# A change to a kernel

A Trainium2 kernel in raw Bass. Each change is traced through the code before it is run; then its result is given, and at the end why.

## The inputs

From the reference program:

~~~python
kernel_name = 'mk_gnn_resnorm_d4_gnn_r8_47f09b'
~~~

The reference program's inputs, by name, type and shape:

~~~text
x: float32 [6250, 128]
src: int32 [100000]
dst: int32 [100000]
edge_attr_64: float32 [100000, 64]
edge_weight: float32 [100000]
L0_gnn_w1: float32 [128, 128]
L0_gnn_b1: float32 [128]
L0_gnn_w2: float32 [128, 128]
L0_gnn_b2: float32 [128]
L1_gnn_hyperedge_weight: float32 [2500]
L1_gnn_W: float32 [128, 128]
L1_gnn_b: float32 [128]
L3_gnn_Wh_w: float32 [64, 128]
L3_gnn_Wh_b: float32 [128]
L3_gnn_Wn_w: float32 [256, 128]
L3_gnn_Wn_b: float32 [128]
L3_gnn_w_e: float32 [128, 1]
L3_gnn_ft_w: float32 [128, 128]
L3_gnn_ft_b: float32 [128]
~~~

## The kernel

This version passes the check below. Parts that the changes do not touch are left out, as marked.

~~~python
import concourse.bass as bass
from concourse import mybir
from contextlib import ExitStack, contextmanager
FP32 = mybir.dt.float32
BF16 = mybir.dt.bfloat16
I32 = mybir.dt.int32
ALU = mybir.AluOpType
ACT = mybir.ActivationFunctionType
AX = mybir.AxisListType
P = 128
N, D = 6250, 128
E, DE = 100000, 64
M = 2500
NB = -(-N // P)
NP = NB * P
U = 16
HALF = U // 2
NI = -(-E // (P * U))
NT = NI * U
FULL = E // P
REST = E - FULL * P
CH = -(-NT // P)
WIN = P
PARK = NP
AW = NP + WIN
U3 = 32
BT = -(-(FULL + 1 + NB) // U3) * U3
ROW = DE + 4
MB = -(-M // P)
MH = M - (MB - 1) * P
# ... lines 31 to 34 left out
G = 4
RG = U // G
NG = NT // G
META = 4
assert NT % G == 0 and BT % META == 0
assert Q3 == 2 * G and U3 // G % RG == 0
assert NI == NB
class Names:
    pass
@contextmanager
def phase(nc, name, semaphores):
    made, S = [], {}
    for s in semaphores.split():
        base, _, n = s.partition("*")
        got = [nc.alloc_semaphore(f"{name}_{base}{k if n else ''}") for k in range(int(n or 1))]
        made += got
        S[base] = got if n else got[0]
    with nc.Block() as block:
        yield S, block
    nc.clear_and_free_semaphores(made)
    nc.all_engine_barrier()
def hold(eng, sem, value):
    eng.wait_ge(sem, value)
    eng.nop(nofuse=True)
def chain(eng, sem):
    count = [0]
    def step(ins):
        count[0] += 1
# ... lines 63 to 71 stand in the diff
    nat = m.scratch
    w3 = CH * P
    natI = [nat[:, k * w3:(k + 1) * w3].bitcast(I32).rearrange("p (c e) -> p c e", e=P) for k in range(2)]
    natF = [nat[:, (2 + k) * w3:(3 + k) * w3].rearrange("p (c e) -> p c e", e=P) for k in range(3)]
    with phase(nc, "prepare", "filled loaded_edges loaded_x loaded_w iota dve hw_row consts nat transposed evacuated "
                              "diag replicated rep_used span_ready wT wT_used prefilled fill hist_ready "
                              "hist_used degree root scaled stored") as (S, block):
        FT = (CH - 1) * P
        LT = FULL - FT
        @block.sync
        def _(sp):
            sp.wait_ge(S["filled"], 6)
            for k, e in enumerate((a.src, a.dst)):
                sp.dma_start(natI[k][:, 0:CH - 1, :], e[0:FT * P].rearrange("(c p e) -> p c e", p=P, e=P)).then_inc(S["loaded_edges"], 16)
                sp.dma_start(natI[k][0:LT, CH - 1, :], e[FT * P:FULL * P].rearrange("(p e) -> p e", e=P)).then_inc(S["loaded_edges"], 16)
                sp.dma_start(natI[k][LT:LT + 1, CH - 1, 0:REST], e[FULL * P:E].rearrange("(p e) -> p e", p=1)).then_inc(S["loaded_edges"], 16)
# ... lines 88 to 103 left out
            sp.dma_start(m.hwn[:, 0:MB - 1], a.hw[0:(MB - 1) * P].rearrange("(b p) -> p b", p=P)).then_inc(S["loaded_w"], 16)
            sp.dma_start(m.hwn[0:MH, MB - 1:MB], a.hw[(MB - 1) * P:M].rearrange("(p o) -> p o", o=1)).then_inc(S["loaded_w"], 16)
# ... lines 106 to 115 left out
        def _(act):
            act.dma_start(m.side[:, 0:M], a.hw.rearrange("(o n) -> o n", o=1).broadcast_to([P, M])).then_inc(S["hw_row"], 16)
# ... lines 118 to 124 left out
        def _(pool):
            nc.gpsimd.iota(m.iotaI[:, :], pattern=[[1, P]], base=0, channel_multiplier=0).then_inc(S["iota"], 1)
            nc.gpsimd.iota(m.pidxI[:, :], pattern=[[0, 1]], base=0, channel_multiplier=1).then_inc(S["iota"], 1)
            nc.gpsimd.iota(m.tI[:, :], pattern=[[1, BT]], base=0, channel_multiplier=0).then_inc(S["iota"], 1)
# ... lines 129 to 134 left out
        def _(v):
# ... lines 136 to 143 left out
            step(V.memset(m.ones[:, :], 1.0))
            step(V.memset(m.zerob[:, :], 0.0))
            step(V.memset(m.zerof[:, :], 0.0))
            step(V.memset(m.src[:, NT:], 0.0))
            v.wait_ge(S["iota"], 3)
            step(V.tensor_copy(m.iota[:, :], m.iotaI[:, :]))
            step(V.tensor_copy(m.iotab[:, :], m.iotaI[:, :]))
            step(V.tensor_copy(m.pidx[:, :], m.pidxI[:, :]))
            step(V.tensor_scalar(m.ident[:, :], m.iota[:, :], m.pidx[:, 0:1], None, ALU.is_equal))
            step(V.tensor_copy(m.identb[:, :], m.ident[:, :]))
            V.tensor_scalar(m.tri[:, :], m.iota[:, :], m.pidx[:, 0:1], None, ALU.is_gt).then_inc(S["consts"], 1)
# ... lines 155 to 158 left out
            step(V.tensor_reduce(m.tmin[:, :], natF[1], AX.X, ALU.min))
            real = natI[0].bitcast(FP32)
            step(V.scalar_tensor_tensor(real, natF[1], PAD, natF[1], ALU.is_lt, ALU.mult))
            step(V.tensor_reduce(m.tmax[:, :], real, AX.X, ALU.max))
            V.tensor_scalar(m.tmin[:, :], m.tmin[:, :], float(PARK), None, ALU.min).then_inc(S["span_ready"], 1)
            v.wait_ge(S["span_ready"], 1)
            for n in range(3 * CH):
                k, c = n // CH, n % CH
                w = min(P, NT - c * P)
                v.wait_ge(S["transposed"], n + 1)
                V.tensor_copy((m.src, m.dst, m.ew)[k][:, c * P:c * P + w], m.ps[:, n % 4, 0:w]).then_inc(S["evacuated"], 1)
            for n in range(2 * CH):
                c, top = n // 2, n % 2
                w = min(P, NT - c * P)
                if n >= 2:
                    v.wait_ge(S["replicated"], n - 1)
                V.tensor_scalar(m.oh[:, n % 2, :], m.ident[:, :], (m.tmin, m.tmax)[top][:, c:c + 1], None, ALU.mult).then_inc(S["diag"], 1)
                v.wait_ge(S["replicated"], n + 1)
                four = m.ps[:, n % 4, 0:w].rearrange("p (t g) -> p t g", g=G)
                V.tensor_reduce((m.gstart, m.glast)[top][:, c * (P // G):c * (P // G) + w // G], four, AX.X,
                                (ALU.min, ALU.max)[top]).then_inc(S["rep_used"], 1)
            v.wait_ge(S["rep_used"], 2 * CH)
            step(V.tensor_tensor(m.glast[0:1, :], m.glast[0:1, :], m.gstart[0:1, :], ALU.subtract))
            step(V.tensor_reduce(m.small[0:1, 0:1], m.glast[0:1, :], AX.X, ALU.max))
# ... lines 183 to 185 left out
            row = m.tabs[0:1, 0:NG]
            step(V.tensor_copy(m.tF[:, :], m.tI[:, :]))
            step(V.tensor_scalar(row, m.gstart[0:1, :], float(M), None, ALU.is_lt))
            step(V.tensor_tensor(row, row, m.tF[0:1, 0:NG], ALU.mult))
            step(V.tensor_reduce(m.small[0:1, 1:2], row, AX.X, ALU.max))
            step(V.tensor_scalar(m.small[0:1, 1:2], m.small[0:1, 1:2], float(U // G), None, ALU.add))
            step(V.tensor_copy(m.smallI[0:1, 1:2], m.small[0:1, 1:2]))
            step(V.tensor_scalar(m.smallI[0:1, 1:2], m.smallI[0:1, 1:2], 2, None, ALU.arith_shift_right))
            for idx, hi, lo in ((m.dst, m.dhi, m.dlo), (m.src, m.shi, m.slo)):
                step(V.tensor_copy(m.wide, idx[:, 0:NT]))
                step(V.tensor_scalar(m.wide, m.wide, 7, None, ALU.arith_shift_right))
                step(V.tensor_copy(hi, m.wide))
                step(V.scalar_tensor_tensor(lo, hi, -float(P), idx[:, 0:NT], ALU.mult, ALU.add))
            step(V.memset(m.shi[:, FULL + 1:NT], 999.0))
# ... lines 200 to 202 left out
            step(V.tensor_copy(m.side[:, M:AW], m.side[:, M - 1:M].to_broadcast([P, AW - M])))
            with v.Fori(0, NI) as i:
                for h in range(2):
                    v.wait_ge(S["hist_used"], i * 2 + h + 1)
                    cols = bass.ds(i * U + h * HALF, HALF)
                    V.tensor_tensor(m.ohhi[:, h * HALF:(h + 1) * HALF, :],
                                    m.dhi[:, cols].unsqueeze(2).to_broadcast([P, HALF, NB]),
                                    m.iota[:, 0:NB].unsqueeze(1).to_broadcast([P, HALF, NB]), ALU.is_equal).then_inc(S["hist_ready"], 1)
                    for k in range(HALF):
                        V.tensor_scalar(m.ohlo[:, h * HALF + k, :], m.iotab[:, :], m.dlo[:, bass.ds(i * U + h * HALF + k, 1)],
# ... lines 213 to 219 left out
            V.tensor_tensor(m.t[:, :, :], m.x[:, :, :], m.dinv[:, :].unsqueeze(2).to_broadcast([P, NB, D]), ALU.mult).then_inc(S["scaled"], 1)
        @block.tensor
        def _(pe):
            T = nc.tensor
# ... lines 224 to 226 left out
            for n in range(3 * CH):
                k, c = n // CH, n % CH
                w = min(P, NT - c * P)
# ... lines 230 to 235 left out
            for n in range(2 * CH):
                w = min(P, NT - n // 2 * P)
                pe.wait_ge(S["diag"], n + 1)
                pe.wait_ge(S["evacuated"], 3 * CH)
                if n >= 4:
                    pe.wait_ge(S["rep_used"], n - 3)
                T.matmul(m.ps[:, n % 4, 0:w], m.ones[:, :], m.oh[:, n % 2, 0:w], start=True, stop=True).then_inc(S["replicated"], 1)
            T.matmul(m.ps[:, 7, 0:NB], m.zerob[:, :], m.zerob[:, 0:NB], start=True, stop=False)
            with pe.Fori(0, NI) as i:
                for h in range(2):
                    for k in range(HALF):
                        pe.wait_ge(S["hist_ready"], i * 2 * (HALF + 1) + h * (HALF + 1) + k + 2)
                        last = T.matmul(m.ps[:, 7, 0:NB], m.ohlo[:, h * HALF + k, :], m.ohhi[:, h * HALF + k, :],
                                        start=False, stop=False)
                    last.then_inc(S["hist_used"], 1)
# ... lines 251 to 256 stand in the diff
            if isinstance(iters, int):
                return iters
            return eng.value_load(iters, min_val=1, max_val=NI if dst_order else BT // U)
        def loops(eng, body, head=None):
            def bases(i, n, r):
                body(eng.snap(i * U), eng.snap(n), eng.snap(n * U), i, r)
            if not dst_order:
                if head:
                    head(None, None)
                with eng.Fori(0, iterations(eng)) as i:
                    bases(i, i, 0)
                return
            R, I = eng.value_load(m.smallI[0:1, 0:1], min_val=1, max_val=NB + 1), iterations(eng)
            with eng.Fori(0, R) as r:
                if head:
# ... lines 272 to 283 left out
        def _(pool):
            pool.sem_inc(S["idx_ready"], 1)
            def stage(t0, h):
                cols, here = bass.ds(t0 + HALF * h, HALF), slice(HALF * (h % 2), HALF * (h % 2) + HALF)
                nc.gpsimd.tensor_copy(m.idx[:, here], idx[:, cols]).then_inc(S["idx_ready"], 1)
            def head(r, n):
                if n is not None:
                    hold(pool, S["idx_ready"], n * 2 + r + 1)
                    hold(pool, S["used"], n * NQ + 2)
                stage(0, 0)
            def body(t0, n, nt, i, r):
                for h in range(2):
                    hold(pool, S["idx_ready"], n * 2 + r + h + 2)
                    for k in range(HALF * h, HALF * h + HALF):
                        if k == HALF * h + G:
                            hold(pool, S["used"], n * NQ + 2 * h + 4)
                            stage(t0, h + 1)
                        nc.gpsimd.indirect_dma_start(g[:, k, :], None, table,
                                                     bass.IndirectOffsetOnAxis(m.idx[:, k:k + 1], 0)).then_inc(S["landed"][k], 16)
            loops(pool, body, head)
        @block.tensor
        def _(pe):
            pe.sem_inc(S["used"], NQ)
            def body(t0, n, nt, i, r):
                for k in range(U):
                    q, e = k // G, k % G
                    if e == 0:
                        pe.wait_ge(S["onehot"], (n + r) * NQ + q + 1)
                        if dst_order:
                            pe.wait_ge(S["added"], n * NQ + q + 1)
                        else:
# ... lines 315 to 321 stand in the diff
                        last.then_inc(S["used"], 1)
            loops(pe, body)
# ... lines 324 to 332 stand in the diff
                step(V.memset(m.shift[:, :], 0.0))
                step(V.memset(off[:, NT:NT + U], 0.0))
# ... lines 335 to 341 stand in the diff
                    k = bass.ds(t0 + G * q + e, 1)
                    last = V.tensor_scalar(m.oh[:, G * q + e, :], m.iota[:, :], off[:, k], weight[:, k], ALU.is_equal, ALU.mult)
                last.then_inc(S["onehot"], 1)
            def head(r, n):
# ... lines 346 to 357 stand in the diff
                    onehots(0, q)
            def body(t0, n, nt, i, r):
                if dst_order:
                    start = window_starts(nc, mybir.EngineType.DVE, m, i * NQ, NQ)
# ... lines 362 to 376 stand in the diff
                        w = m.agg[:, bass.ds(start[G * q + e], WIN)]
                        V.tensor_tensor(w, w, m.ps[:, q, e * P:(e + 1) * P], ALU.add).then_inc(S["added"], 1)
                if side:
                    side.iteration(v, i, t0, n, nt, S)
            loops(v, body, head)
# ... lines 382 to 397 stand in the diff
                        accum_out=m.cnt[:, bass.ds(i, 1)]).then_inc(S["side"], 1)
        cols = bass.ds(t0, U)
        V.tensor_tensor(m.hwe[:, cols], m.hwe[:, cols], m.picked[:, :], ALU.add).then_inc(S["side"], 1)
        v.wait_ge(S["side"], n * 2 + 2)
# ... lines 402 to 418 stand in the diff
def bucket_starts(nc, m):
    with phase(nc, "starts", "dve cnt_in_psum ends ends_in_psum") as (S, block):
        @block.vector
        def _(v):
            V, step = nc.vector, chain(v, S["dve"])
            v.wait_ge(S["cnt_in_psum"], 2)
            step(V.tensor_copy(m.bI[:, :], m.ps[:, 0, 0:NB]))
            step(V.tensor_scalar(m.bF[:, :], m.bI[:, :], float(P - 1), None, ALU.add))
            step(V.tensor_copy(m.bI[:, :], m.bF[:, :]))
            step(V.tensor_scalar(m.bI[:, :], m.bI[:, :], 7, None, ALU.arith_shift_right))
            step(V.tensor_copy(m.bF[:, :], m.bI[:, :]))
            step(V.tensor_tensor_scan(m.ends[:, :], m.ones[:, 0:1].to_broadcast([P, NB]), m.bF[:, :], 0.0, ALU.mult, ALU.add))
            step(V.tensor_tensor(m.bF[:, :], m.ends[:, :], m.bF[:, :], ALU.subtract))
            step(V.tensor_scalar(m.bF[:, :], m.bF[:, :], float(P), -1.0, ALU.mult, ALU.add))
            step(V.tensor_tensor(m.first[:, :], m.bF[:, :], m.ps[:, 1, 0:NB], ALU.add))
            for col, u, sh in ((2, U, 4), (3, U3, 5)):
                step(V.tensor_scalar(m.small[0:1, col:col + 1], m.ends[0:1, NB - 1:NB], float(u - 1), None, ALU.add))
# ... lines 436 to 441 left out
        def _(pe):
            nc.tensor.matmul(m.ps[:, 0, 0:NB], m.ones[:, :], m.cnt[:, :], start=True, stop=True).then_inc(S["cnt_in_psum"], 1)
# ... lines 444 to 446 left out
def bucket_edges(nc, m, a):
    NQ, QT = 4, U // 4
    lo = m.gather[:, 0:U * P].rearrange("p (t n) -> p t n", n=P)
    hi = m.cumhi
    with phase(nc, "bucket", f"attr*{NQ} meta*{NQ} idx_ready scattered*{U} ready used_half weighed dve degree root started") as (S, block):
# ... lines 452 to 454 left out
        def _(sp):
            def quarter(i, q):
                t0 = 4 * q
                sp.dma_start(m.erow[:, t0:t0 + QT, 0:DE],
                             a.attr[bass.ds((i * U + t0) * P, QT * P), :].rearrange("(t p) d -> p t d", p=P)).then_inc(S["attr"][q], 16)
            for q in range(NQ):
                quarter(0, q)
            with sp.Fori(1, NI - 1) as i:
                for q in range(NQ):
                    for k in range(QT * q, QT * q + QT):
                        hold(sp, S["scattered"][k], i * 16)
                    quarter(i, q)
            i = NI - 1
            for q in range(NQ):
                for k in range(QT * q, QT * q + QT):
                    hold(sp, S["scattered"][k], i * 16)
# ... lines 471 to 477 left out
        def _(act):
            def body(i, tiles):
                for h in range(2):
# ... lines 481 to 484 left out
                    nc.scalar.copy(m.idx[:, h * HALF:(h + 1) * HALF], m.rank[:, bass.ds(i * U + h * HALF, HALF)]).then_inc(S["idx_ready"], 1)
                    for q in (2 * h, 2 * h + 1):
                        w = min(QT, tiles - q * QT)
                        c4, r4 = bass.ds(i * U + q * QT, w), m.erow[:, QT * q:QT * q + w, :]
# ... lines 489 to 498 left out
        def _(pool):
            def scatter(k, n):
                nc.gpsimd.indirect_dma_start(a.bucketed, bass.IndirectOffsetOnAxis(m.idx[0:n, k:k + 1], 0), m.erow[0:n, k, :],
                                             None).then_inc(S["scattered"][k], 16)
            with pool.Fori(0, NI - 1) as i:
                for q in range(NQ):
                    hold(pool, S["idx_ready"], i * 2 + q // 2 + 1)
                    hold(pool, S["attr"][q], i * 16 + 16)
                    hold(pool, S["meta"][q], i * 3 + 3)
# ... lines 508 to 511 left out
            for q in range(NQ):
# ... lines 513 to 519 left out
        def _(v):
            V, step = nc.vector, chain(v, S["dve"])
            v.sem_inc(S["used_half"], 2)
            with v.Fori(0, NI) as i:
                for h in range(2):
                    v.wait_ge(S["used_half"], i * 2 + h + 1)
                    cols = bass.ds(i * U + h * HALF, HALF)
                    hh = hi[:, h * HALF:(h + 1) * HALF, :]
                    V.tensor_tensor(hh, m.shi[:, cols].unsqueeze(2).to_broadcast([P, HALF, NB]),
                                    m.iota[:, 0:NB].unsqueeze(1).to_broadcast([P, HALF, NB]), ALU.is_equal).then_inc(S["weighed"], 1)
                    v.wait_ge(S["weighed"], i * 2 + h + 1)
                    V.tensor_tensor(hh, hh, m.hwe[:, cols].unsqueeze(2).to_broadcast([P, HALF, NB]), ALU.mult).then_inc(S["ready"], 1)
                    for k in range(HALF):
                        V.tensor_scalar(lo[:, h * HALF + k, :], m.iota[:, :], m.slo[:, bass.ds(i * U + h * HALF + k, 1)],
# ... lines 534 to 539 left out
        def _(pe):
            nc.tensor.matmul(m.ps[:, 7, 0:NB], m.zerof[:, :], m.zerof[:, 0:NB], start=True, stop=False).then_inc(S["started"], 1)
            with pe.Fori(0, NI) as i:
                for h in range(2):
                    for k in range(HALF):
                        pe.wait_ge(S["ready"], i * 2 * (HALF + 1) + h * (HALF + 1) + k + 2)
                        last = nc.tensor.matmul(m.ps[:, 7, 0:NB], lo[:, h * HALF + k, :], hi[:, h * HALF + k, :],
                                                start=False, stop=False)
                    last.then_inc(S["used_half"], 1)
# ... lines 549 to 551 left out
def bcast(cols):
    return cols.unsqueeze(2).to_broadcast([P, cols.shape[1], D])
def agg_blocks(nc, m, name, blocks, ub, rhs, use, after, store, clear=True, extra=None):
    slots = m.gather[:, 0:ub * P].rearrange("p (j n) -> p j n", n=P)
    with phase(nc, name, "slot in_psum emptied dve done stored cleared") as (S, block):
        @block.scalar
        def _(act):
            with act.Fori(0, blocks // ub) as i:
                for j in range(ub):
                    act.wait_ge(S["in_psum"], i * ub + j + 1)
                    nc.scalar.copy(slots[:, j, :], m.agg[:, bass.ds((i * ub + j) * P, P)]).then_inc(S["slot"], 1)
# ... lines 563 to 596 left out
def row_blocks(nc, m, name, rows, rhs, width, use, before, after, hidden=None):
    v3 = lambda k: m.gather[:, k * UB * P:(k + 1) * UB * P].rearrange("p (j n) -> p j n", n=P)
    row, col, hid = v3(0), v3(1), v3(2)
    with phase(nc, name, "rows_ok row turned col hid_psum hid out emptied_t emptied_h emptied dve") as (S, block):
# ... lines 601 to 603 left out
        def _(act):
            act.wait_ge(S["rows_ok"], 1)
            with act.Fori(0, NB // UB) as i:
                for j in range(UB):
                    act.wait_ge(S["turned"], i * UB + j + 1)
                    nc.scalar.copy(row[:, j, :], rows[:, bass.ds(i * UB + j, 1), :].rearrange("p o d -> p (o d)")).then_inc(S["row"], 1)
# ... lines 610 to 652 left out
def layernorm(nc, m, name, store, before=None, after=None):
    sq = m.gather[:, 0:NB * D].rearrange("p (b d) -> p b d", d=D)
    halves = (slice(0, NB // 2), slice(NB // 2, NB))
    with phase(nc, name, "dve centered squared var root done stored") as (S, block):
        @block.vector
        def _(v):
# ... lines 659 to 662 left out
            step(V.tensor_reduce(mean, m.x[:, :, :], AX.X, ALU.add))
            step(V.tensor_scalar(mean, mean, 1.0 / D, None, ALU.mult))
            for h in halves:
                V.tensor_tensor(m.x[:, h, :], m.x[:, h, :], bcast(mean[:, h]), ALU.subtract).then_inc(S["centered"], 1)
            for k, h in enumerate(halves):
                v.wait_ge(S["squared"], k + 1)
                step(V.tensor_reduce(rstd[:, h], sq[:, h, :], AX.X, ALU.add))
            V.tensor_scalar(rstd[:, :], rstd[:, :], 1.0 / D, 1e-5, ALU.mult, ALU.add).then_inc(S["var"], 1)
# ... lines 671 to 673 left out
            step(V.tensor_tensor(m.x[:, :, :], m.x[:, :, :], bcast(rstd[:, :]), ALU.mult))
# ... lines 675 to 691 left out
def windows_of_buckets(nc, m):
    with phase(nc, "windows", "dve cmp in_psum") as (S, block):
        @block.vector
        def _(v):
            V, step = nc.vector, chain(v, S["dve"])
            V.tensor_scalar(m.tabs[0:NB, :], m.tF[0:NB, :], m.endp[0:NB, 0:1], None, ALU.is_ge).then_inc(S["cmp"], 1)
            v.wait_ge(S["in_psum"], 2)
            for k in range(2):
                step(V.tensor_scalar(m.start[:, k * (BT // 2):(k + 1) * (BT // 2)], m.ps[:, k, 0:BT // 2], float(P), None, ALU.mult))
# ... lines 701 to 708 left out
            step(V.tensor_scalar(m.start[:, 0:BT], m.dst[:, 0:BT], float(M - 1), None, ALU.min))
        @block.tensor
        def _(pe):
            pe.wait_ge(S["cmp"], 1)
            for k in range(2):
                nc.tensor.matmul(m.ps[:, k, 0:BT // 2], m.ones[0:NB, :], m.tabs[0:NB, k * (BT // 2):(k + 1) * (BT // 2)],
                                 start=True, stop=True).then_inc(S["in_psum"], 1)
def attend(nc, m, a):
    J = U3 // G
    C = U3 // Q3
# ... lines 719 to 722 left out
    with phase(nc, "attend", f"rows*{RG} landed*{J} idx_ready used now turned copied onehot hidden summed scored "
                             "max_in max_turned max_new max_spread max_set negated expd z weights added masked fell distance reset") as (S, block):
# ... lines 725 to 736 left out
        def _(sp):
            def body(i, slots, exists):
                n0 = snap(sp, i * J)
                for s in slots:
                    if not (isinstance(i, int) and s < RG):
                        hold(sp, S["turned"], n0 + (s - RG + 1))
                    k = s % RG * G
                    sp.dma_start(attr[:, k:k + G, :],
                                 a.bucketed[bass.ds((i * U3 + s * G) * P, G * P), 0:DE].rearrange("(t p) d -> p t d", p=P)).then_inc(S["rows"][s % RG], 16)
            run(sp, body, 0)
        @block.gpsimd
        def _(pool):
            def body(i, slots, exists):
                n0 = snap(pool, i * J)
                for s in slots:
                    hold(pool, S["idx_ready"], n0 + (s + 1))
                    if not isinstance(i, int):
                        hold(pool, S["used"], n0 + (s - J + 1))
                    for k in range(G * s, G * s + G):
                        nc.gpsimd.indirect_dma_start(g[:, k, :], None, a.table2,
                                                     bass.IndirectOffsetOnAxis(m.idx[:, k:k + 1], 0)).then_inc(S["landed"][s], 16)
            run(pool, body, 0)
        @block.scalar
        def _(act):
            A = nc.scalar
            def cast(j, tile):
                A.copy(m.idx[:, j * G:(j + 1) * G], m.dst[:, bass.ds(tile, G)]).then_inc(S["idx_ready"], 1)
            for j in range(J):
                cast(j, j * G)
            def body(i, slots, exists):
                n0, q0 = snap(act, i * J), snap(act, i * C)
                t0 = snap(act, i * U3)
                for s in slots:
                    if exists(s):
                        reached(act, S["weights"], n0 + (s - J + 1))
                        A.copy(m.now[:, s * G:(s + 1) * G], m.off[:, bass.ds(t0 + s * G, G)]).then_inc(S["now"], 1)
# ... lines 773 to 777 left out
                        reached(act, S["onehot"], n0 + s)
                        for e in range(G):
                            last = A.activation(m.junk[:, e, :], m.iota[:, :], ACT.Square, scale=-1.0, bias=m.now[:, s * G + e:s * G + e + 1])
                        last.then_inc(S["distance"], 1)
                        act.wait_ge(S["distance"], n0 + (s + 1))
                        reached(act, S["turned"], n0 + (s - 2 + 1))
                        A.activation(m.ohb[:, G * h:G * h + G, :], m.junk[:, 0:G, :], ACT.Relu, scale=-1.0, bias=m.ones[:, 0:1]).then_inc(S["onehot"], 1)
# ... lines 785 to 801 left out
        def _(pe):
            T = nc.tensor
            def body(i, slots, exists):
                n0, q0 = snap(pe, i * J), snap(pe, i * C)
                t0, c0, a0, r0 = snap(pe, i * U3), snap(pe, i * 2 * J), snap(pe, i * G * J), snap(pe, i * (J // RG) * 16)
                for s in slots:
                    if exists(s):
                        h = s % 2
                        hold(pe, S["rows"][s % RG], r0 + (s // RG + 1) * 16)
                        pe.wait_ge(S["onehot"], n0 + (s + 1))
                        if not (isinstance(i, int) and s < 2):
                            hold(pe, S["copied"], c0 + 2 * (s - 2 + 1))
# ... lines 814 to 816 left out
                        for e in range(G):
                            last = T.transpose(m.psb[:, h, (4 + e) * P:(5 + e) * P], m.ohb[:, G * h + e, :], m.identb[:, :])
                        last.then_inc(S["turned"], 1)
# ... lines 820 to 824 left out
                    if exists(r):
                        h = r % 2
                        start = window_starts(nc, mybir.EngineType.PE, m, t0 + r * G, G)
                        pe.wait_ge(S["copied"], c0 + 2 * (r + 1))
                        reached(pe, S["summed"], n0 + (r - 2 + 1))
                        for e in range(G):
                            out = m.ps[:, 2 + h, e * P:(e + 1) * P]
                            T.matmul(out, m.eT[:, 2 * h + e // 2, :], m.Wh[:, e % 2, :], start=True, stop=False)
                            last = T.matmul(out, m.ohT[:, G * h + e, :], m.side[:, bass.ds(start[e], P)], start=False, stop=True)
                        last.then_inc(S["hidden"], 1)
                    if s % 2 and exists(s - 3):
                        pe.wait_ge(S["max_new"], q0 + (q + 1))
                        T.matmul(m.ps[:, 7, 0:1], m.ones[0:1, :], m.mnew[0:1, 0:1], start=True, stop=True).then_inc(S["max_spread"], 1)
                    r = s - 4
                    if exists(r):
                        h = r % 2
                        pe.wait_ge(S["weights"], n0 + (r + 1))
                        reached(pe, S["added"], a0 + G * (r - 2 + 1))
                        for e in range(G):
                            last = T.matmul(m.ps[:, 4 + h, e * P:(e + 1) * P], g[:, r % J * G + e, 0:D], m.oh[:, G * h + e, :], start=True, stop=True)
                        last.then_inc(S["used"], 1)
            run(pe, body, 4)
        @block.vector
        def _(v):
# ... lines 849 to 852 left out
            def body(i, slots, exists):
                n0, q0, q2 = snap(v, i * J), snap(v, i * C), snap(v, i * 2 * C)
                t0, a0, l0 = snap(v, i * U3), snap(v, i * G * J), snap(v, i * 16 * G)
                for s in slots:
                    q = (s - 4) // 2
                    if s % 2 == 0 and exists(s - 4):
                        v.wait_ge(S["max_turned"], q0 + (q + 1))
                        V.tensor_reduce(m.mnew[0:1, 1:2], m.ps[0:1, 6, 0:P], AX.X, ALU.max).then_inc(S["max_set"], 1)
# ... lines 861 to 863 left out
                    if exists(r):
                        h, q5 = r % 2, r // 2
                        v.wait_ge(S["expd"], q2 + 2 * (q5 + 1))
                        if r % 2 == 0:
                            reached(v, S["z"], q0 + q5)
                            k = q5 % C
                            V.tensor_scalar(m.z[:, 0:1], m.z[:, 0:1], m.c[:, k:k + 1], m.zq[:, k % 2:k % 2 + 1], ALU.mult, ALU.add).then_inc(S["z"], 1)
                        reached(v, S["used"], n0 + (r - 2 + 1))
                        for e in range(G):
                            k = r % J * G + e
                            last = V.tensor_scalar(m.oh[:, G * h + e, :], m.iota[:, :], m.now[:, k:k + 1], m.p[:, k:k + 1], ALU.is_equal, ALU.mult)
                        last.then_inc(S["weights"], 1)
                    r6 = s - 6
                    if exists(r6):
                        start = window_starts(nc, mybir.EngineType.DVE, m, t0 + r6 * G, G)
                        v.wait_ge(S["used"], n0 + (r6 + 1))
                    def add(e):
                        if exists(r6):
                            reached(v, S["added"], a0 + (r6 * G + e))
                            w, ps = m.agg[:, bass.ds(start[e], WIN)], m.ps[:, 4 + r6 % 2, e * P:(e + 1) * P]
                            if r6 % 2 == 0 and e == 0:
                                k = r6 // 2 % C
                                V.scalar_tensor_tensor(w, w, m.c[:, k:k + 1], ps, ALU.mult, ALU.add).then_inc(S["added"], 1)
                            else:
                                V.tensor_tensor(w, w, ps, ALU.add).then_inc(S["added"], 1)
# ... lines 889 to 899 left out
                    if s % 2 == 0 and exists(s - 4):
# ... lines 901 to 903 left out
                        V.tensor_copy(m.hist[:, bass.ds(q0 + q, 1)], m.ps[:, 7, 0:1])
                        V.tensor_scalar(m.negm[:, 0:1], m.ps[:, 7, 0:1], -1.0, None, ALU.mult).then_inc(S["negated"], 1)
# ... lines 906 to 908 left out
                    if s % 2 and exists(s - 3):
                        k = q % C
                        v.wait_ge(S["now"], n0 + (s - 2 + 1))
                        V.tensor_scalar(m.valid[:, 0:Q3], m.now[:, k * Q3:(k + 1) * Q3], 0.0, LOW, ALU.is_lt, ALU.mult).then_inc(S["masked"], 1)
                    add(2)
                    if exists(r):
                        v.wait_ge(S["summed"], n0 + (r + 1))
                        for e in range(G):
                            k = r % J * G + e
                            last = V.scalar_tensor_tensor(m.hid[:, G * h + e, :], m.hid[:, G * h + e, :], 0.0, m.bias[:, 5, :], ALU.max, ALU.mult,
                                                          accum_out=m.sc[:, k:k + 1])
                        last.then_inc(S["scored"], 1)
                    add(3)
                    if s % 2 and exists(s - 3):
                        cols = slice(q % C * Q3, (q % C + 1) * Q3)
                        v.wait_ge(S["scored"], n0 + (s - 2 + 1))
                        v.wait_ge(S["masked"], q2 + (2 * q + 1))
                        V.tensor_tensor(m.sc[:, cols], m.sc[:, cols], m.valid[:, 0:Q3], ALU.add).then_inc(S["masked"], 1)
                        v.wait_ge(S["masked"], q2 + (2 * q + 2))
                        V.tensor_reduce(m.mx[:, :], m.sc[:, cols], AX.X, ALU.max).then_inc(S["max_in"], 1)
            run(v, body, 6)
def gnn_kernel(nc, x, src, dst, attr, ew, w1, b1, w2, b2, hw, W, b, Wh, bh, Wn, bn, we, ft, ftb, out):
    with ExitStack() as ctx, nc.allow_non_contiguous_dma(reason="2400 hyperedge weights"):
# ... lines 932 to 934 left out
        a.x, a.src, a.dst, a.attr, a.ew, a.hw = x, src, dst, attr, ew, hw
# ... lines 936 to 942 left out
        m.agg, m.side = sb("agg", [P, AW]), sb("side_rows", [P, AW])
# ... lines 944 to 946 left out
        m.wide = up[:, 0:NT].bitcast(I32)
        m.dhi, m.dlo, m.cum = up[:, NT:2 * NT], up[:, 2 * NT:3 * NT], up[:, 3 * NT:4 * NT]
# ... lines 949 to 958 left out
        m.tabs = sb("tabs", [P, BT])
# ... lines 960 to 964 left out
        m.gstart, m.glast = sb("group_start", [P, NG]), sb("group_last", [P, NG])
        m.oh = sb("onehots", [P, U, P])
        m.junk = sb("junk", [P, 4, P])
        m.picked = sb("picked", [P, U])
        m.iotaI, m.pidxI = sb("iota_i", [P, P], I32), sb("pidx_i", [P, 1], I32)
        m.iota, m.iotab, m.pidx = sb("iota", [P, P]), sb("iota_b", [P, P], BF16), sb("pidx", [P, 1])
        m.ident, m.identb, m.tri, m.ones = sb("ident", [P, P]), sb("ident_b", [P, P], BF16), sb("tri", [P, P]), sb("ones", [P, P])
# ... lines 972 to 978 left out
        m.dinv, m.deg, m.de, m.dv, m.cnt, m.first, m.ends, m.bF, m.rstd, m.fac = (
            nb(n) for n in ("dinv", "deg", "de", "dv", "cnt", "first", "ends", "bF", "rstd", "fac"))
# ... lines 981 to 993 left out
        m.ps = ctx.enter_context(nc.psum_tensor("ps", [P, 8, 512], FP32))
        m.psb = m.ps[:, :, :].bitcast(BF16)
        V = nc.vector
# ... lines 997 to 1065 left out
        def last(v, step):
# ... lines 1067 to 1077 left out
def softmax_factors(nc, m):
    NQ = BT // Q3
    with phase(nc, "factors", "dve z_in_psum dif expd diag fac_psum") as (S, block):
        @block.vector
        def _(v):
            V, step = nc.vector, chain(v, S["dve"])
            mask = m.tabs[0:NB, 0:NQ]
# ... lines 1085 to 1092 left out
            V.tensor_scalar(m.oh[0:NB, 0, 0:NB], m.ident[0:NB, 0:NB], m.small[0:NB, 6:7], None, ALU.mult).then_inc(S["diag"], 1)
# ... lines 1094 to 1102 left out
        def _(pe):
            nc.tensor.matmul(m.ps[:, 0, 0:1], m.ones[:, :], m.z[:, 0:1], start=True, stop=True).then_inc(S["z_in_psum"], 1)
            pe.wait_ge(S["diag"], 1)
            nc.tensor.matmul(m.ps[:, 1, 0:NB], m.ones[0:NB, :], m.oh[0:NB, 0, 0:NB], start=True, stop=True).then_inc(S["fac_psum"], 1)
# ... lines 1107 to 1125 left out
~~~

## The check

Each version is built for the chip and then run in the instruction-level simulator with its race detector on. The run must end, and the outputs must be finite and agree with the reference within bounds. A version can fail by a data race, a semaphore race, a deadlock, NaN or inf, wrong values, a read of memory that it has not written, or a refusal by the build. The simulator fills memory that was never written with NaN and refuses most reads of bytes that still belong to an earlier tile.

## Change 1, to the kernel above

~~~diff
--- before.py
+++ after.py
@@ -63,9 +63,9 @@
         ins.then_inc(sem, 1)
         eng.wait_ge(sem, count[0])
     return step
-def window_starts(nc, engine, m, at, count):
-    return nc.values_load_multi_w_load_instructions(m.startI[0:1, bass.ds(at, count)], engines=[engine], min_val=0, max_val=PARK,
-                                                    skip_runtime_bounds_check_because="clamped to PARK")[1]
+def window_starts(nc, engine, m, at, count, most=PARK):
+    return nc.values_load_multi_w_load_instructions(m.startI[0:1, bass.ds(at, count)], engines=[engine], min_val=0, max_val=most,
+                                                    skip_runtime_bounds_check_because="clamped to it")[1]
 def node_view(dram, rows, width=D):
     return dram[0:rows, :].rearrange("(b p) d -> p b d", p=P)
 def prepare(nc, m, a):
@@ -251,6 +251,7 @@
             T.matmul(m.ps[:, 7, 0:NB], m.zerob[:, :], m.zerob[:, 0:NB], start=False, stop=True).then_inc(S["hist_used"], 1)
 def aggregate(nc, m, a, name, table, idx, dst_order, iters, weight=None, side=None, meta=None):
     off, NQ = m.off, U // G
+    NS = side.sums if side else NQ
     g = m.gather[:, 0:U * D].rearrange("p (t d) -> p t d", d=D)
     with phase(nc, name, f"landed*{U} idx_ready used onehot added round dve side picked meta") as (S, block):
         def iterations(eng):
@@ -315,7 +316,7 @@
                             pe.wait_ge(S["added"], nt + G * q + G)
                     pe.wait_ge(S["landed"][k], nt + 16)
                     if dst_order:
-                        last = nc.tensor.matmul(m.ps[:, q, 0:P], g[:, k, :], m.oh[:, k, :], start=e == 0, stop=e == G - 1)
+                        last = nc.tensor.matmul(m.ps[:, q % NS, 0:P], g[:, k, :], m.oh[:, k, :], start=e == 0, stop=e == G - 1)
                     else:
                         last = nc.tensor.matmul(m.ps[:, q, e * P:(e + 1) * P], g[:, k, :], m.oh[:, k, :], start=True, stop=True)
                     if e == G - 1:
@@ -324,9 +325,10 @@
         @block.vector
         def _(v):
             V = nc.vector
-            a0 = NQ if dst_order else U
+            a0 = NS if dst_order else U
             v.sem_inc(S["added"], a0)
             step = chain(v, S["dve"])
+            step(V.tensor_copy(m.ps[:, 7, 512 - P:512], m.iota[:, :]))
             if side:
                 side.before(v, step, S)
             if dst_order:
@@ -335,7 +337,7 @@
             def onehots(t0, q):
                 here = m.oh[:, G * q:G * q + G, :]
                 if weight is None:
-                    V.tensor_tensor(here, m.iota[:, :].unsqueeze(1).to_broadcast([P, G, P]),
+                    V.tensor_tensor(here, m.ps[:, 7, 512 - P:512].unsqueeze(1).to_broadcast([P, G, P]),
                                     off[:, bass.ds(t0 + G * q, G)].unsqueeze(2).to_broadcast([P, G, P]), ALU.is_equal).then_inc(S["onehot"], 1)
                     return
                 for e in range(G):
@@ -346,12 +348,13 @@
                 if dst_order:
                     gs = m.glast[:, :]
                     V.tensor_scalar(gs, m.gstart[:, :], m.shift[:, 0:1], float(PARK), ALU.add, ALU.min).then_inc(S["round"], 1)
-                    v.wait_ge(S["round"], r * 4 + 1)
+                    v.wait_ge(S["round"], r * 5 + 1)
                     V.tensor_copy(m.startI[0:1, 0:NG], gs[0:1, :]).then_inc(S["round"], 1)
+                    V.tensor_scalar(m.startI[0:1, NG:2 * NG], gs[0:1, :], float(M), None, ALU.min).then_inc(S["round"], 1)
                     V.tensor_tensor(off[:, 0:NT].rearrange("p (t g) -> p t g", g=G), m.dst[:, 0:NT].rearrange("p (t g) -> p t g", g=G),
                                     gs.unsqueeze(2).to_broadcast([P, NG, G]), ALU.subtract).then_inc(S["round"], 1)
                     V.tensor_scalar(m.shift[:, :], m.shift[:, :], float(WIN), None, ALU.add).then_inc(S["round"], 1)
-                    hold(v, S["round"], r * 4 + 4)
+                    hold(v, S["round"], r * 5 + 5)
                 for q in range(NQ):
                     if dst_order:
                         v.wait_ge(S["used"], n * NQ + q + 1)
@@ -362,15 +365,14 @@
                 else:
                     start = window_starts(nc, mybir.EngineType.DVE, m, t0, U)
                 if side:
-                    for q in range(NQ):
-                        side.quarter(v, n, q, start[q], (n + r) * NQ, S)
+                    side.quarters(v, n, i, (n + r) * NQ, S)
                 for q in range(NQ):
                     v.wait_ge(S["used"], n * NQ + q + 1 + NQ)
                     onehots(t0 + U, q)
                     if dst_order:
                         v.wait_ge(S["added"], n * NQ + q + a0)
                         w = m.agg[:, bass.ds(start[q], WIN)]
-                        V.tensor_tensor(w, w, m.ps[:, q, 0:P], ALU.add).then_inc(S["added"], 1)
+                        V.tensor_tensor(w, w, m.ps[:, q % NS, 0:P], ALU.add).then_inc(S["added"], 1)
                         continue
                     for e in range(G):
                         v.wait_ge(S["added"], nt + G * q + e + a0)
@@ -382,16 +384,24 @@
 class HyperedgeWeights:
     def __init__(self, nc, m):
         self.nc, self.m = nc, m
+        self.sums = 2
+        self.cols = M + WIN
+        self.hw = m.ps[:, 2:8, :].rearrange("p b n -> p (b n)")[:, 0:self.cols]
     def before(self, v, step, S):
-        pass
-    def quarter(self, v, n, q, start, made, S):
+        m, V = self.m, self.nc.vector
+        for k in range(0, self.cols, 512):
+            w = min(512, self.cols - k)
+            step(V.tensor_copy(self.hw[:, k:k + w], m.side[:, k:k + w]))
+    def quarters(self, v, n, i, made, S):
         m, V, NQ = self.m, self.nc.vector, U // G
-        v.wait_ge(S["onehot"], made + q + 1)
-        V.tensor_tensor(m.junk[:, :, :], m.oh[:, G * q:G * q + G, :],
-                        m.side[:, bass.ds(start, WIN)].unsqueeze(1).to_broadcast([P, G, WIN]), ALU.mult).then_inc(S["picked"], 1)
-        v.wait_ge(S["picked"], n * 2 * NQ + 2 * q + 1)
-        V.tensor_reduce(m.picked[:, G * q:G * q + G], m.junk[:, :, :], AX.X, ALU.add).then_inc(S["picked"], 1)
-        v.wait_ge(S["picked"], n * 2 * NQ + 2 * q + 2)
+        at = window_starts(self.nc, mybir.EngineType.DVE, m, i * NQ + NG, NQ, M)
+        for q in range(NQ):
+            v.wait_ge(S["onehot"], made + q + 1)
+            V.tensor_tensor(m.junk[:, :, :], m.oh[:, G * q:G * q + G, :],
+                            self.hw[:, bass.ds(at[q], WIN)].unsqueeze(1).to_broadcast([P, G, WIN]), ALU.mult).then_inc(S["picked"], 1)
+            v.wait_ge(S["picked"], n * 2 * NQ + 2 * q + 1)
+            V.tensor_reduce(m.picked[:, G * q:G * q + G], m.junk[:, :, :], AX.X, ALU.add).then_inc(S["picked"], 1)
+            v.wait_ge(S["picked"], n * 2 * NQ + 2 * q + 2)
     def iteration(self, v, i, t0, n, nt, S):
         m, V = self.m, self.nc.vector
         V.tensor_scalar(m.tabs[:, 0:NT], m.shi, m.iota[:, bass.ds(i, 1)], None, ALU.is_equal, ALU.add,
@@ -402,17 +412,20 @@
 class BucketRanks:
     def __init__(self, nc, m):
         self.nc, self.m = nc, m
+        self.sums = 4
     def before(self, v, step, S):
         step(self.nc.vector.memset(self.m.rank[:, :], 0.0))
-    def quarter(self, v, n, q, start, made, S):
+        step(self.nc.vector.memset(self.m.ps[:, 7, 0:1], 1.0))
+    def quarters(self, v, n, i, made, S):
         pass
     def iteration(self, v, i, t0, n, nt, S):
         m, V = self.m, self.nc.vector
-        mask, cum = m.tabs[:, 0:NT], m.cum
+        flat = m.ps[:, 4:6, :].rearrange("p b n -> p (b n)")
+        mask, cum = m.tabs[:, 0:NT], flat[:, 0:NT]
         b = bass.ds(i, 1)
         V.tensor_scalar(mask, m.shi, m.iota[:, b], None, ALU.is_equal).then_inc(S["side"], 1)
         v.wait_ge(S["side"], n * 3 + 1)
-        V.tensor_tensor_scan(cum, m.ones[:, 0:1].to_broadcast([P, NT]), mask, m.first[:, b], ALU.mult, ALU.add).then_inc(S["side"], 1)
+        V.tensor_tensor_scan(cum, m.ps[:, 7, 0:1].to_broadcast([P, NT]), mask, m.first[:, b], ALU.mult, ALU.add).then_inc(S["side"], 1)
         hold(v, S["side"], n * 3 + 2)
         V.copy_predicated(m.rank[:, 0:NT], mask.bitcast(I32), cum).then_inc(S["side"], 1)
         v.wait_ge(S["side"], n * 3 + 3)
~~~

### Trace

1. The diff, hunk by hunk.
 - `window_starts` gains `most`, default `PARK`.
 - `aggregate` gains `NS`: `side.sums`, or `NQ` = 4 without a side.
 - The PE destination for `dst_order` becomes bank `q % NS`.
 - `a0` becomes `NS`. A chained copy puts `m.iota` into bank 7, columns 384..511.
 - `onehots` without weight reads that PSUM copy.
 - `head` writes `startI[NG:2*NG]` and counts `round` by 5.
 - `body` calls `side.quarters`, and the add reads bank `q % NS`.
 - `HyperedgeWeights` has sums 2, a table `hw` in banks 2..7, a filling `before`, and a second start load capped at M.
 - `BucketRanks` has sums 4, a 1.0 at bank 7 column 0, and `cum` in banks 4..5.

2. Constants. NB = ceil(6250/128) = 49. NI = ceil(100000/2048) = 49, NT = 784, NG = 196, NQ = 4. FULL = 781, and BT rounds 831 up to 832. PARK = 6272, AW = 6400.

3. Does `hw` collide with the iota copy in bank 7? `self.cols` = 2500 + 128 = 2628 = 5*512 + 68. The table fills banks 2..6 and bank 7 columns 0..67. The iota copy occupies 384..511, so 316 columns stay between. In `BucketRanks`, `flat[:, 0:784]` takes bank 4 and 272 columns of bank 5, and the constant sits in bank 7 column 0. PE writes banks 0..3 there, and banks 0..1 for the hyperedge side. No bytes overlap, and PE shares no bank with the tables.

4. Are the tables written before the first read? The iota copy, the six table copies (k = 0, 512, 1024, 1536, 2048, 2560, last width 68) and both memsets go through `step`, which waits on `dve` after each. The source `m.side[:, 0:2628]` is DMA data up to 2499 and `m.side[:, M:AW]`, written in `prepare` by a `step`. The phase ends in an all-engine barrier. The later `onehots` and scans are on the same engine after those waits.

5. Do two banks suffice for the ring? Let g = n*4 + q. PE waits `added` >= g + 1, and the start value is 2, so it needs g - 1 adds.
 - g = 0: 1 <= 2, passes. g = 1: 2 <= 2, passes.
 - g = 2: 3 needs one add, that of group 0, which used bank 0. g = 3 needs group 1's add.
 - g = 4, the next trip: q = 0, bank 0, previous user group 2; value 5 needs three adds, groups 0..2.
 - Last of a 49-trip round, g = 195: bank 1, needs 194 adds, so group 193's has finished.
 Since 4 is a multiple of 2, the bank alternates over trips and rounds too. Bank reuse is ordered.

6. Could the smaller ring deadlock? In trip n, DVE waits `used` >= n*4 + q + 5, that is, group g done. PE needs only adds up to g - 2, which DVE issued earlier in its own order. The DVE wait `added` >= g + 2 asks for g adds, its own past ones. One-hots for g were made a trip earlier or in `head`. `quarters` waits only on `onehot` and `picked`. Nothing in the cycle waits forward.

7. Do `start` flags of one group destroy another? The Trainium skill's PSUM page says `first_mm` clears the bits of the whole bank in the written quadrants. Each bank has one open group at a time, since g + 2 starts after add g, and PE runs matmuls in order. DVE reads of bank g % 2 follow `used`, and the next PE write there follows `added`. A bank collision between PE and DVE is closed by that pair.

8. `round`: five increments per head, namely gs, startI copy, startI clamp, off and shift. Round 0 waits 1, then holds 5; round 1 waits 6, then holds 10; round r waits 5r + 1 and 5r + 5. Before head r the value is 5r, so the wait means the gs write alone. The copy and the clamp both read `gs` and write disjoint columns. The hold with its nop precedes both register loads of `body`. The next head rewrites startI after those loads in the same sequencer's order.

9. Is `startI` wide enough? 2*NG = 392. Its allocation is left out, but `attend` loads from `t0 + r * G` over BT = 832 columns of it. The new load starts at i*4 + 196: 196 at i = 0, 292 at i = 24, 388 at i = 48, ending at 392.

10. Does the clamp change the picked weight? For gs = 1000, `at` = 1000 and the window equals the old one. For gs = 2400, `at` = 2400 and columns 2400..2527 hold the same values as `m.side`. For gs = 5000, the old window was wholly the fill value side[M-1]; the new one is columns 2500..2627, also all fill. `off` still subtracts the unclamped `gs`, so the one-hot column is unchanged. The capped start plus WIN ends at 2628, exactly the view's width.

11. Operand legality. The Trainium skill's PSUM page allows VectorE at most one tensor input from PSUM, and 4-byte writes.
 - `onehots`: iota in PSUM, `off` in SBUF.
 - `quarters`: `m.oh` in SBUF, `hw` in PSUM, output `junk` in SBUF.
 - Scan: ones in PSUM, `mask` in SBUF, pointer `first` in SBUF, fp32 output in PSUM.
 - `copy_predicated`: mask in SBUF, `cum` in PSUM.
 - Add: `w` in SBUF, bank in PSUM.
 Each has one PSUM tensor input. Windows of `hw` can straddle banks and the scan output crosses from bank 4 to 5. The one-bank rule is stated for a matmul output; the advanced page of the skill permits one instruction to read several banks. A DVE write across banks is not addressed there, though the layout is contiguous, 2 KiB per bank. This remains the least supported point.

12. Same-engine hazards in the side paths. `quarters` keeps `picked` waits 2q + 1 and 2q + 2 after n*8, so junk and picked are ordered before reuse and before `iteration`. `BucketRanks` keeps its three `side` counts: mask waited, scan held, copy waited. `cum` in PSUM is overwritten next trip only after count 3n + 3. The `quarters` signatures match the call in both classes.

13. Register use: four starts plus four capped starts are live together, while the non-dst path already loads 16. The non-dst path has NS = 4 and a0 = 16 as before; its PE writes reach banks 0..3 only, clear of bank 7.

14. Forecast. No fault emerges. The riskiest new access is the DVE read of the two-bank ring, closed by `pe.wait_ge(S["added"], n * NQ + q + 1)` with `a0 = NS`. The remaining doubt is the builder's view of bank-crossing DVE operands. A pass is expected.

Verdict before the run: it passes the check (chance of passing: 80 in 100).

### Result

The version passed the check. It also gave the right result on a Trainium2 chip.

## Why change 1 passed

A near version failed with a data race:

~~~text
PsumBankConflict: PSUM bank conflict (core 0): DVE READ(ps) and the earlier PE WRITE(ps) both use PSUM bank 0, partitions 0-31, and nothing orders them: the earlier instruction is PE instruction #838 and engine DVE is only synchronized with PE instructions through #828.
Prior Instruction I-1197 :  PE Matmult wait:S[hop1_landed13]>=R[PE_tmp_1194] out=[dt.float32@ps_set+384:[[4096, 128], [1, 128]]] in=[dt.float32@onehots_set+1664:[[2048, 128], [1, 128]], dt.float32@gathered_set+1664:[[8192, 128], [1, 128]]] start_tensor_calc=False stop_tensor_calc=False tile_size=(128, 128) tile_position=(0, 0) 
[cut]
~~~

From that version to this one (the hunks that bear on the fault; 4 others are left out):

~~~diff
--- before.py
+++ after.py
@@ -252,4 +252,5 @@
 def aggregate(nc, m, a, name, table, idx, dst_order, iters, weight=None, side=None, meta=None):
     off, NQ = m.off, U // G
+    NS = side.sums if side else NQ
     g = m.gather[:, 0:U * D].rearrange("p (t d) -> p t d", d=D)
     with phase(nc, name, f"landed*{U} idx_ready used onehot added round dve side picked meta") as (S, block):
@@ -316,5 +317,5 @@
                     pe.wait_ge(S["landed"][k], nt + 16)
                     if dst_order:
-                        last = nc.tensor.matmul(m.ps[:, 0, q * P:(q + 1) * P], g[:, k, :], m.oh[:, k, :], start=e == 0, stop=e == G - 1)
+                        last = nc.tensor.matmul(m.ps[:, q % NS, 0:P], g[:, k, :], m.oh[:, k, :], start=e == 0, stop=e == G - 1)
                     else:
                         last = nc.tensor.matmul(m.ps[:, q, e * P:(e + 1) * P], g[:, k, :], m.oh[:, k, :], start=True, stop=True)
@@ -325,8 +326,8 @@
         def _(v):
             V = nc.vector
-            a0 = NQ if dst_order else U
+            a0 = NS if dst_order else U
             v.sem_inc(S["added"], a0)
             step = chain(v, S["dve"])
-            step(V.tensor_copy(m.ps[:, 7, 0:P], m.iota[:, :]))
+            step(V.tensor_copy(m.ps[:, 7, 512 - P:512], m.iota[:, :]))
             if side:
                 side.before(v, step, S)
@@ -372,5 +373,5 @@
                         v.wait_ge(S["added"], n * NQ + q + a0)
                         w = m.agg[:, bass.ds(start[q], WIN)]
-                        V.tensor_tensor(w, w, m.ps[:, 0, q * P:(q + 1) * P], ALU.add).then_inc(S["added"], 1)
+                        V.tensor_tensor(w, w, m.ps[:, q % NS, 0:P], ALU.add).then_inc(S["added"], 1)
                         continue
                     for e in range(G):
@@ -384,22 +385,22 @@
     def __init__(self, nc, m):
         self.nc, self.m = nc, m
+        self.sums = 2
         self.cols = M + WIN
-        self.hw = m.ps[:, 1:7, :].rearrange("p b n -> p (b n)")[:, 0:self.cols]
-        self.at = m.startI[:, NG:2 * NG]
+        self.hw = m.ps[:, 2:8, :].rearrange("p b n -> p (b n)")[:, 0:self.cols]
     def before(self, v, step, S):
         m, V = self.m, self.nc.vector
-        step(V.tensor_scalar(self.at[0:1, :], m.gstart[0:1, :], float(M), None, ALU.min))
-        hold(v, S["dve"], 1)
         for k in range(0, self.cols, 512):
             w = min(512, self.cols - k)
             step(V.tensor_copy(self.hw[:, k:k + w], m.side[:, k:k + w]))
-    def quarter(self, v, n, q, start, made, S):
+    def quarters(self, v, n, i, made, S):
         m, V, NQ = self.m, self.nc.vector, U // G
-        v.wait_ge(S["onehot"], made + q + 1)
-        V.tensor_tensor(m.junk[:, :, :], m.oh[:, G * q:G * q + G, :],
-                        m.side[:, bass.ds(start, WIN)].unsqueeze(1).to_broadcast([P, G, WIN]), ALU.mult).then_inc(S["picked"], 1)
-        v.wait_ge(S["picked"], n * 2 * NQ + 2 * q + 1)
-        V.tensor_reduce(m.picked[:, G * q:G * q + G], m.junk[:, :, :], AX.X, ALU.add).then_inc(S["picked"], 1)
-        v.wait_ge(S["picked"], n * 2 * NQ + 2 * q + 2)
+        at = window_starts(self.nc, mybir.EngineType.DVE, m, i * NQ + NG, NQ, M)
+        for q in range(NQ):
+            v.wait_ge(S["onehot"], made + q + 1)
+            V.tensor_tensor(m.junk[:, :, :], m.oh[:, G * q:G * q + G, :],
+                            self.hw[:, bass.ds(at[q], WIN)].unsqueeze(1).to_broadcast([P, G, WIN]), ALU.mult).then_inc(S["picked"], 1)
+            v.wait_ge(S["picked"], n * 2 * NQ + 2 * q + 1)
+            V.tensor_reduce(m.picked[:, G * q:G * q + G], m.junk[:, :, :], AX.X, ALU.add).then_inc(S["picked"], 1)
+            v.wait_ge(S["picked"], n * 2 * NQ + 2 * q + 2)
     def iteration(self, v, i, t0, n, nt, S):
         m, V = self.m, self.nc.vector
@@ -412,15 +413,18 @@
     def __init__(self, nc, m):
         self.nc, self.m = nc, m
+        self.sums = 4
     def before(self, v, step, S):
         step(self.nc.vector.memset(self.m.rank[:, :], 0.0))
-    def quarter(self, v, n, q, start, made, S):
+        step(self.nc.vector.memset(self.m.ps[:, 7, 0:1], 1.0))
+    def quarters(self, v, n, i, made, S):
         pass
     def iteration(self, v, i, t0, n, nt, S):
         m, V = self.m, self.nc.vector
-        mask, cum = m.tabs[:, 0:NT], m.cum
+        flat = m.ps[:, 4:6, :].rearrange("p b n -> p (b n)")
+        mask, cum = m.tabs[:, 0:NT], flat[:, 0:NT]
         b = bass.ds(i, 1)
         V.tensor_scalar(mask, m.shi, m.iota[:, b], None, ALU.is_equal).then_inc(S["side"], 1)
         v.wait_ge(S["side"], n * 3 + 1)
-        V.tensor_tensor_scan(cum, m.ones[:, 0:1].to_broadcast([P, NT]), mask, m.first[:, b], ALU.mult, ALU.add).then_inc(S["side"], 1)
+        V.tensor_tensor_scan(cum, m.ps[:, 7, 0:1].to_broadcast([P, NT]), mask, m.first[:, b], ALU.mult, ALU.add).then_inc(S["side"], 1)
         hold(v, S["side"], n * 3 + 2)
         V.copy_predicated(m.rank[:, 0:NT], mask.bitcast(I32), cum).then_inc(S["side"], 1)
~~~

The change was most likely to break where TensorE fills one sum while VectorE reads another. The near version kept all four sums in bank 0: `m.ps[:, 0, q * P:(q + 1) * P]`, with `a0 = NQ`. Columns were disjoint, but `used` told VectorE only that its own group was finished, and four credits let TensorE run up to three groups ahead of the one being added. The message shows this. The matmul waiting on `hop1_landed13` (k = 13, so q = 3) writes `ps_set+384`, while VectorE, synchronized only through PE #828, reads bank 0. The read is likely the add of an earlier group; the message does not name it.

Here the destination is `m.ps[:, q % NS, 0:P]` and `a0` is `NS`. TensorE waits `added` >= g + 1 from a start of NS, so bank g % NS is rewritten only after the add of group g - NS. With NS = 2 that is group g - 2, and with NS = 4 group g - 4. A neighbouring group lies in another bank. The kernel before the change had the same protection through `m.ps[:, q, 0:P]`.

The hyperedge table sits in banks 2 to 7, which TensorE does not write in that phase. The deciding rule is in the PSUM page: two engines must be ordered per bank × quadrant, not per address. The message reports the same rule.

The trace in hindsight. The forecast was right. Step 5 decided it by counting the two-bank ring, with step 7 tying bank reuse to `used` and `added`. Step 5 counts only NS = 2. For `BucketRanks`, NS = 4, so group g needs g - 3 adds, and bank reuse is ordered there too. Step 9 infers the width of `startI` from the `attend` loads, since its allocation is left out. Step 11 left open VectorE operands that cross banks; the simulator pass settles that the builder and checker accept the six-bank table and the scan output over banks 4 and 5, and the right result on the chip settles that they worked there.

To carry over. When a change repacks PSUM accumulators to free banks, check that no bank holds one group being written by TensorE while VectorE reads another, and, where one counted add frees one bank as with `dst_order` here, that the initial credit does not exceed the number of banks in the ring.
